# A change to a kernel

A Trainium2 kernel in raw Bass. Each change is traced through the code before it is run; then its result is given, and at the end why.

## The inputs

The reference program's inputs, by name, type and shape:

~~~text
x: float32 [1, 128, 256, 256]
L0_conv_x2d: float32 [1, 256, 256, 128]
L0_conv_norm_w: float32 [256]
L0_conv_norm_b: float32 [256]
L0_conv_qkv_w: float32 [768, 256]
L0_conv_x2d_w: float32 [8, 128]
L0_conv_gate_w: float32 [256, 256]
L0_conv_gate_b: float32 [256]
L0_conv_final_w: float32 [256, 256]
L0_conv_final_b: float32 [256]
L1_conv_w_in: float32 [768, 256]
L1_conv_b_in: float32 [768]
L1_conv_w_out: float32 [256, 256]
L1_conv_b_out: float32 [256]
~~~

## The kernel

This version passes the check below. Parts that the changes do not touch are left out, as marked.

~~~python
from contextlib import ExitStack
import numpy as np
import concourse.bass as bass
from concourse import mybir
F32 = mybir.dt.float32
F32R = mybir.dt.float32r
ALU = mybir.AluOpType
ACT = mybir.ActivationFunctionType
P = 128
ROWS, TOK, CH = 128, 256, 256
CB = CH // P
TB = TOK // P
GROUP = CH // 32
EPS = 1e-5
H0, D0 = 8, 32
HG = H0 * D0 // P
HPG = P // D0
PAIRS0 = H0 // 2
PAIR = 128
H1, D1 = 4, 64
HP = H1 // 2
BAND = 16
HALO = 32
WIN = P + HALO
SPAN = slice(P - HALO, P - HALO + 2 * WIN)
FAR = 1.0e30
HIGH, LOW = 0, 1
PRODUCTS = ((HIGH, HIGH), (LOW, HIGH), (HIGH, LOW))
UNROLL = 4
XSLOTS = 4
XCHUNK = 1024
QUAD = 32
JCHUNK = 2 * P // QUAD
class Row:
    def __init__(self, loop, base):
        self.loop, self.base = loop, base
    def __add__(self, n):
        return Row(self.loop, self.base + n)
    @property
    def exists(self):
        return self.loop is not None or 0 <= self.base < ROWS
    def times(self, per, plus=0, of=1):
        fixed = per * (self.base // of) + plus
        return fixed if self.loop is None else self.loop * (per * UNROLL // of) + fixed
    def tokens(self):
        return bass.ds(self.times(TOK), TOK)
def wait(eng, sem, value):
    if isinstance(value, int):
        if value > 0:
            eng.wait_ge(sem, value)
    else:
        eng.wait_ge(sem, value)
def over_rows(eng, before, after, body):
    for m in range(-before, UNROLL):
        body(Row(None, m))
    with eng.bass.Fori(0, ROWS // UNROLL - 2, engines=[eng.engine], hint_back_edge=True) as i:
        for k in range(UNROLL):
            body(Row(i, UNROLL + k))
    for m in range(ROWS - UNROLL, ROWS + after):
        body(Row(None, m))
def over_chunks(eng, count, body):
    body(lambda per, fixed: fixed, True)
    with eng.Fori(0, count // 2 - 2) as i:
        body(lambda per, fixed: i * per + (per + fixed), True)
    body(lambda per, fixed: (count // 2 - 1) * per + fixed, False)
def conv_preact_kernel(nc, xT, x_nat, pairT, w0_d, wf0_d, pair_w, vec0, w1_d, wf1_d, vec1, bv1, ident_d, group_d, band_d, x1T, outT):
    x_v = xT.rearrange("(c p) t -> p c t", p=P)
    x_tok_v = x_nat.rearrange("(b p) c -> p b c", p=P)
    x1_v = x1T.rearrange("(c p) t -> p c t", p=P)
    out_v = outT.rearrange("(c p) t -> p c t", p=P)
    with ExitStack() as ctx:
        def sb(name, shape, dt=F32):
            return ctx.enter_context(nc.sbuf_tensor(name, shape, dt))
        def sem(name):
            return ctx.enter_context(nc.semaphore(name))
        ident = sb("ident", [P, P])
        group_mean = sb("group_mean", [P, P])
        band = sb("band", [P, TB, WIN])
        w0 = sb("w0", [P, 2, CB, 4 * CH], F32R)
        wf0 = sb("wf0", [P, 2, CB, CH], F32R)
        pairw_sb = sb("pairw_sb", [P, QUAD])
        vec0_sb = sb("vec0_sb", [P, 4, CB])
        w1 = sb("w1", [P, 2, CB, 3 * CH], F32R)
        wf1 = sb("wf1", [P, 2, CB, CH], F32R)
        vec1_sb = sb("vec1_sb", [P, 3, CB])
        bv1_sb = sb("bv1_sb", [P, CH])
        minus_half = sb("minus_half", [P, CB])
        half_gate_b = sb("half_gate_b", [P, CB])
        b_q1 = sb("b_q1", [P, CB])
        gstat0 = sb("gstat0", [P, CB, ROWS * TOK // 512, 6])
        gstat1 = sb("gstat1", [P, CB, ROWS, 6])
        ch_mv = sb("ch_mv", [P, CB, 2])
# ... lines 93 to 104 left out
        neg_bias = sb("neg_bias", [P, TB, H0, TOK])
        x_sb = sb("x_sb", [P, XSLOTS, CB, TOK])
        x_tok = sb("x_tok", [P, 2, TB, CH])
        g_tok = sb("g_tok", [P, 2, TB, CH])
        g_sb = g_tok[:].rearrange("p r b c -> p r (b c)").rearrange("p r (c t) -> p r c t", c=CB)
        ln_st = sb("ln_st", [P, TB, 6])
        ln_mv = sb("ln_mv", [P, TB, 2])
        ln_var = sb("ln_var", [P, TB])
        ln_rstd = sb("ln_rstd", [P, TB])
        xn = sb("xn", [P, TB, CH])
        xnT = sb("xnT", [P, CB, TOK])
        src = sb("src", [P, 2, 2, CB, TOK], F32R)
        nqT = sb("nqT", [P, 2, 2, CB, TOK], F32R)
        kT = sb("kT", [P, 2, 2, CB, TOK], F32R)
        v_sb = sb("v_sb", [P, 4, TB, CH])
        gate = sb("gate", [P, 2, HG, TOK])
        prob = sb("prob", [P, H0, TB, TOK])
        row_min = sb("row_min", [P, H0, TB])
        row_sum = sb("row_sum", [P, H0, TB])
        row_inv = sb("row_inv", [P, H0, TB])
        probT = sb("probT", [P, HG, HPG, TB, TOK])
        att_sum = sb("att_sum", [P, HG, TOK])
        att = sb("att", [P, 2, HG, TOK], F32R)
        y_sb = sb("y_sb", [P, 2, CB, TOK])
        prob1 = prob[:].rearrange("p (r g a) b t -> p r g a b t", r=2, a=2)
        row_min1 = sb("row_min1", [P, 2, HP, 2, TB])
        row_sum1 = sb("row_sum1", [P, 2, HP, 2, TB])
        row_inv1 = sb("row_inv1", [P, 2, HP, 2, TB])
        probT1 = probT[:, :, 0:2].rearrange("p s a b t -> p s a (b t)")[:, :, :, 0:2 * WIN]
        stage = prob[:].rearrange("p h b t -> p (h b t)")
        sizes = (4 * CH, CH, 3 * CH)
        starts = (0, CB * 4 * CH, CB * 5 * CH)
        w0_in, wf0_in, w1_in = (stage[:, s0:s0 + CB * n].rearrange("p (c n) -> p c n", c=CB)
                                for s0, n in zip(starts, sizes))
        wf1_in = probT[:].rearrange("p s a b t -> p (s a b t)")[:, 0:CB * CH].rearrange("p (c n) -> p c n", c=CB)
        score = ctx.enter_context(nc.psum_tensor("score", [P, 4, TB, TOK], F32))
        turn = ctx.enter_context(nc.psum_tensor("turn", [P, 2 * TOK], F32))
        mix = ctx.enter_context(nc.psum_tensor("mix", [P, 2, TOK], F32))
        work = ctx.enter_context(nc.psum_tensor("work", [P, 2, 2, TOK], F32))
        consts_in = sem("consts_in")
# ... lines 145 to 184 left out
        k_done = [sem(f"k_done{n}") for n in range(2)]
        v_done = [sem(f"v_done{n}") for n in range(2)]
        gate_done = sem("gate_done")
        y_done = [sem(f"y_done{n}") for n in range(2)]
        y_stats = sem("y_stats")
        score_done = [sem(f"score_done{n}") for n in range(2)]
        min_done = [sem(f"min_done{n}") for n in range(2)]
        exp_done = [sem(f"exp_done{n}") for n in range(2)]
        inv_done = [sem(f"inv_done{n}") for n in range(2)]
        norm_done = [sem(f"norm_done{n}") for n in range(2)]
        turn_ps = [[sem(f"turn_ps{n}_{a}") for a in range(2)] for n in range(2)]
        turn_done = [[sem(f"turn_done{n}_{a}") for a in range(2)] for n in range(2)]
        mix_ps = [sem(f"mix_ps{n}") for n in range(2)]
        att_done = [sem(f"att_done{n}") for n in range(2)]
        prob1_clear = sem("prob1_clear")
        y_out = [[sem(f"y_out{n}_{s}") for s in range(2)] for n in range(2)]
        NXC = ROWS * TOK // XCHUNK
        XSTATS = CB * XCHUNK // 512
        NJC = TOK // JCHUNK
        pool_passed, act_passed, dve_passed, sp_passed, pe_passed = (
            sem(f"{e}_passed") for e in ("pool", "act", "dve", "sp", "pe"))
        def apart(eng, passed):
            eng.sem_inc(passed, 1)
        everything = slice(0, CH)
        weights = ((w0, w0_in, ((everything, -1.0), (slice(CH, 4 * CH), 1.0))),
                   (wf0, wf0_in, ((everything, 0.5),)),
                   (w1, w1_in, ((everything, -float(D1) ** -0.5), (slice(CH, 3 * CH), 1.0))),
                   (wf1, wf1_in, ((everything, 1.0),)))
        block = ctx.enter_context(nc.Block())
        @block.sync
        def _(sp):
            sp.wait_ge(pairw_clear, 1)
            for to, of in ((w0_in, w0_d), (wf0_in, wf0_d), (w1_in, w1_d), (wf1_in, wf1_d), (ident[:], ident_d),
                           (group_mean[:], group_d), (band[:], band_d), (pairw_sb[:, 0:H0], pair_w), (vec0_sb[:], vec0),
                           (vec1_sb[:], vec1)):
                sp.dma_start(to, of).then_inc(consts_in, 16)
            sp.dma_start(bv1_sb[:], bv1.broadcast_to([P, CH])).then_inc(consts_in, 16)
            def chunks(plus, more):
                for b in range(2):
                    wait(sp, x_chunk_used, plus(2 * XSTATS, XSTATS * (b - 1)))
                    apart(sp, sp_passed)
                    sp.dma_start(x_chunk[:, b], x_v[:, :, bass.ds(plus(2 * XCHUNK, b * XCHUNK), XCHUNK)]
                                 ).then_inc(x_chunk_in[b], 16)
            over_chunks(sp, NXC, chunks)
            def rows(n, of, to):
                def body(m):
                    if (m + -1).exists:
                        wait(sp, y_done[n], m.times(CB))
                        apart(sp, sp_passed)
                        sp.dma_start(to[:, :, (m + -1).tokens()], y_sb[:, (m.base - 1) % 2]
                                     ).then_inc(y_out[n][(m.base - 1) % 2], 16)
                    if (m + 3).exists and (m.loop is not None or m.base + 3 < ROWS):
                        slot = (m.base + 3) % XSLOTS
                        sp.dma_start(x_sb[:, slot], of[:, :, (m + 3).tokens()]).then_inc(x_in[n][slot], 16)
                        if n == 0:
                            wait(sp, g_done[0], (m + 3).times(1, -1))
                            apart(sp, sp_passed)
                            sp.dma_start(x_tok[:, (m.base + 3) % 2], x_tok_v[:, bass.ds((m + 3).times(TB), TB), :]
                                         ).then_inc(x_tok_in[(m.base + 3) % 2], 16)
                over_rows(sp, 3, 1, body)
                for s in range(2):
                    sp.wait_ge(y_out[n][s], 16 * ROWS // 2)
            rows(0, x_v, x1_v)
            rows(1, x1_v, out_v)
        @block.gpsimd
        def _(pool):
# ... lines 251 to 253 left out
            def power(n):
                pool.wait_ge(consts_set, 2)
                pool.wait_ge(gn_chain[n], 7)
                pool.tensor_tensor(gn_scale[n][:], gn_var[:], minus_half[:], ALU.pow).then_inc(gn_rstd[n], 1)
                pool.wait_ge(gn_ready[n], 1)
            power(0)
            pool.wait_ge(gn_row_done, 1)
            def body0(m):
                nxt, far = m + 1, m + 2
                def norms(r, g):
                    wait(pool, inv_done[0], r.times(PAIRS0, g + 1))
                    apart(pool, pool_passed)
                    for h in (2 * g, 2 * g + 1):
                        for ib in range(TB):
                            pool.tensor_scalar(prob[:, h, ib], prob[:, h, ib], row_inv[:, h, ib:ib + 1],
                                               1.0, ALU.mult, ALU.mult).then_inc(norm_done[0], 1)
                if m.exists:
                    norms(m, 1)
                if far.exists:
                    wait(pool, x_tok_in[m.base % 2], far.times(16, 16, of=2))
                    wait(pool, xn_done, m.times(TB, TB))
                    apart(pool, pool_passed)
                    g = g_tok[:, m.base % 2]
                    pool.tensor_tensor(g, x_tok[:, m.base % 2], gn_row[:, 0].unsqueeze(1).broadcast_to([P, TB, CH]),
                                       ALU.mult).then_inc(gn_scaled, 1)
                    wait(pool, gn_scaled, far.times(1, 1))
                    pool.tensor_tensor(g, g, gn_row[:, 1].unsqueeze(1).broadcast_to([P, TB, CH]), ALU.add
                                       ).then_inc(g_done[0], 1)
                if m.exists:
                    norms(m, 2)
                if far.exists:
                    wait(pool, ln_var_done, far.times(1, 1))
                    apart(pool, pool_passed)
                    pool.tensor_tensor(ln_rstd[:], ln_var[:], minus_half[:], ALU.pow).then_inc(ln_rstd_done, 1)
                if m.exists:
                    norms(m, 3)
                if nxt.exists:
                    norms(nxt, 0)
            over_rows(pool, 2, 0, body0)
            pool.wait_ge(turn_ps[0][1], PAIRS0 * ROWS)
            pool.memset(prob[:], 0.0).then_inc(prob1_clear, 1)
            power(1)
            def body1(m):
                far = m + 2
                def norms(r, g):
                    wait(pool, inv_done[1], r.times(HP, g + 1))
                    apart(pool, pool_passed)
                    for a in range(2):
                        for ib in range(TB):
                            w = prob1[:, r.base % 2, g, a, ib, ib * (TOK - WIN):ib * (TOK - WIN) + WIN]
                            pool.tensor_scalar(w, w, row_inv1[:, r.base % 2, g, a, ib:ib + 1], 1.0,
                                               ALU.mult, ALU.mult).then_inc(norm_done[1], 1)
                if m.exists:
                    norms(m, 0)
                if far.exists:
                    wait(pool, x_in[1][far.base % XSLOTS], far.times(16, 16, of=XSLOTS))
                    wait(pool, src_done[1], far.times(1, -1))
                    apart(pool, pool_passed)
                    for cb in range(CB):
                        ins = pool.tensor_scalar(g_sb[:, far.base % 2, cb], x_sb[:, far.base % XSLOTS, cb],
                                                 gn_scale[1][:, cb:cb + 1], gn_shift[1][:, cb:cb + 1],
                                                 ALU.mult, ALU.add)
                    ins.then_inc(g_done[1], 1)
                if m.exists:
                    norms(m, 1)
            over_rows(pool, 2, 0, body1)
        @block.tensor
        def _(pe):
            pe.wait_ge(consts_in, 16 * 11)
            def pair_bias(plus, more):
                for b in range(2):
                    wait(pe, pair_in[b], plus(16, 16))
                    wait(pe, bias_copied, plus(2, b - 1))
                    for n in range(P // QUAD):
                        ins = pe.matmul(score[n * QUAD:(n + 1) * QUAD, b].rearrange("p b t -> p (b t)"), pairw_sb[:],
                                        pair_chunk[:, b, 2 * n:2 * n + 2].rearrange("p j t -> p (j t)"),
                                        start=True, stop=True, skip_group_check=True)
                    ins.then_inc(bias_ps, 1)
                    wait(pe, bias_copied, plus(2, b + 1))
                    wait(pe, bias_done, plus(4, 2 * b - 2))
                    for n in range(2 * TB):
                        ins = pe.transpose(score[:, 2 + b, n // TB, n % TB * P:(n % TB + 1) * P],
                                           bias_rows[:, b, n * P:(n + 1) * P], ident[:])
                    ins.then_inc(bias_turned, 1)
            over_chunks(pe, NJC, pair_bias)
            def group_sums(n):
                pe.wait_ge(gn_chain[n], 2)
                pe.matmul(mix[:, 0, 0:CB], group_mean[:], ch_mv[:, :, 0], start=True, stop=True).then_inc(gn_ps[n], 1)
                pe.wait_ge(gn_chain[n], 6)
                pe.matmul(mix[:, 0, CB:2 * CB], group_mean[:], gn_sq[:], start=True, stop=True).then_inc(gn_ps[n], 1)
            group_sums(0)
            pe.wait_ge(gn_diag_set, 2 * CB)
            pe.matmul(turn[:], ones[:], gn_diag[:].rearrange("p n c q -> p (n c q)"), start=True, stop=True
                      ).then_inc(gn_row_ps, 1)
            pe.wait_ge(weights_set, sum(len(scales) for _, _, scales in weights))
            def project(out, w, cols, x):
                for cb in range(CB):
                    terms = [(kb, part) for kb in range(CB) for part in PRODUCTS]
                    for n, (kb, (of_w, of_x)) in enumerate(terms):
                        ins = pe.matmul(out[:, cb], w[:, of_w, kb, cols + cb * P:cols + (cb + 1) * P], x[:, of_x, kb],
                                        start=n == 0, stop=n == len(terms) - 1)
                return ins
            def project_tokens(out, w, cols, x):
                for tb in range(TB):
                    terms = [(kb, part) for kb in range(CB) for part in PRODUCTS]
                    for n, (kb, (of_w, of_x)) in enumerate(terms):
                        ins = pe.matmul(out[:, tb], x[:, of_x, kb, tb * P:(tb + 1) * P], w[:, of_w, kb, cols:cols + CH],
                                        start=n == 0, stop=n == len(terms) - 1)
                return ins
            def body0(m):
                last, nxt, far = m + -1, m + 1, m + 2
                x = src[:, nxt.base % 2]
                def scores(r, hg):
                    wait(pe, q_done[0], r.times(1, 1))
                    wait(pe, k_done[0], r.times(1, 1))
                    wait(pe, min_done[0], r.times(TB * H0, TB * HPG * hg))
                    for ib in range(TB):
                        for n, (of_q, of_k) in enumerate(PRODUCTS):
                            for h in range(HPG):
                                q = slice(h * D0, (h + 1) * D0)
                                ins = pe.matmul(score[:, h, ib], nqT[q, r.base % 2, of_q, hg, ib * P:(ib + 1) * P],
                                                kT[q, r.base % 2, of_k, hg], start=n == 0, stop=n == len(PRODUCTS) - 1)
                    ins.then_inc(score_done[0], 1)
                def turns(h):
                    wait(pe, norm_done[0], m.times(TB * H0, TB * (h + 1)))
                    if h % 2 == 0:
                        wait(pe, turn_done[0][1], m.times(PAIRS0, h // 2))
                    else:
                        wait(pe, turn_done[0][0], m.times(PAIRS0, h // 2 + 1))
                    for jb in range(TB):
                        for ib in range(TB):
                            ins = pe.transpose(turn[:, jb * TOK + ib * P:jb * TOK + (ib + 1) * P],
                                               prob[:, h, ib, jb * P:(jb + 1) * P], ident[:])
                    ins.then_inc(turn_ps[0][h % 2], 1)
                def mixes(r, hg):
                    wait(pe, v_done[0], r.times(1, 1))
                    wait(pe, att_sum_done, r.times(1, 0))
                    for a in range(2):
                        wait(pe, turn_done[0][a], r.times(PAIRS0, HPG // 2 * (hg + 1)))
                    for jb in range(TB):
                        for h in range(HPG):
                            c = (HPG * hg + h) * D0
                            ins = pe.matmul(mix[h * D0:(h + 1) * D0, hg], v_sb[:, r.base % 2, jb, c:c + D0],
                                            probT[:, hg, h, jb], start=jb == 0, stop=jb == TB - 1,
                                            skip_group_check=True)
                    ins.then_inc(mix_ps[0], 1)
                if m.exists:
                    scores(m, 1)
# ... lines 402 to 435 left out
                if far.exists:
                    wait(pe, xn_done, far.times(TB, TB))
                    wait(pe, v_done[0], nxt.times(1, 1))
                    for cb in range(CB):
                        for tb in range(TB):
                            ins = pe.transpose(work[:, 0, cb, tb * P:(tb + 1) * P],
                                               xn[:, tb, cb * P:(cb + 1) * P], ident[:])
                    ins.then_inc(t2_done, 1)
                if m.exists:
                    turns(6)
                if nxt.exists:
                    if last.exists:
                        wait(pe, y_done[0], last.times(CB, CB))
                    else:
                        wait(pe, k_done[0], nxt.times(1, 1))
                    project(work[:, 1], w0, 3 * CH, x).then_inc(gate_ps, 1)
                if m.exists:
                    turns(7)
            over_rows(pe, 2, 1, body0)
            group_sums(1)
            pe.wait_ge(y_done[0], CB * ROWS)
            pe.wait_ge(prob1_clear, 1)
            def body1(m):
                last, nxt = m + -1, m + 1
                x = src[:, nxt.base % 2]
                def scores(r, g):
                    wait(pe, q_done[1], r.times(HP, HP))
                    wait(pe, k_done[1], r.times(HP, HP))
                    wait(pe, min_done[1], r.times(4 * HP, 4 * (g + 1 - HP)))
                    for ib in range(TB):
                        j0 = ib * (TOK - WIN)
                        for n, (of_q, of_k) in enumerate(PRODUCTS):
                            for a in range(2):
                                q = slice(a * D1, (a + 1) * D1)
                                ins = pe.matmul(score[:, 2 * g + a, ib, 0:WIN],
                                                nqT[q, r.base % 2, of_q, g, ib * P:(ib + 1) * P],
                                                kT[q, r.base % 2, of_k, g, j0:j0 + WIN],
                                                start=n == 0, stop=n == len(PRODUCTS) - 1)
                                if ib == TB - 1 and n == len(PRODUCTS) - 1:
                                    ins.then_inc(score_done[1], 1)
                def turns(r, g, a):
                    wait(pe, norm_done[1], r.times(4 * HP, 4 * g + 2 * (a + 1)))
                    if a == 0:
                        wait(pe, turn_done[1][1], r.times(HP, g))
                    else:
                        wait(pe, turn_done[1][0], r.times(HP, g + 1))
                    apart(pe, pe_passed)
                    for n, (jb, ib) in enumerate(((1, 0), (1, 1), (0, 0), (0, 1))):
                        ins = pe.transpose(turn[:, n * P:(n + 1) * P], prob1[:, r.base % 2, g, a, ib, jb * P:(jb + 1) * P],
                                           ident[:])
                    ins.then_inc(turn_ps[1][a], 1)
                def mixes(r, g):
                    wait(pe, v_done[1], r.times(1, 1))
                    wait(pe, att_done[1], r.times(1, 0))
                    for a in range(2):
                        wait(pe, turn_done[1][a], r.times(HP, g + 1))
                    for jb in range(TB):
                        i0 = jb * (TOK - WIN)
                        for a in range(2):
                            c = (2 * g + a) * D1
                            ins = pe.matmul(mix[a * D1:(a + 1) * D1, g, i0:i0 + WIN], v_sb[:, r.base % 4, jb, c:c + D1],
                                            probT1[:, g, a, (1 - jb) * WIN:(2 - jb) * WIN], start=jb == 0, stop=jb == TB - 1,
                                            skip_group_check=True)
                    ins.then_inc(mix_ps[1], 1)
                if m.exists:
                    scores(m, 0)
                    scores(m, 1)
                if last.exists:
                    turns(last, 1, 0)
                if nxt.exists:
                    wait(pe, src_done[1], nxt.times(1, 1))
                    wait(pe, v_done[1], m.times(1, 1))
                    project(work[:, 0], w1, 0, x).then_inc(q_ps[1], 1)
                if last.exists:
                    turns(last, 1, 1)
                if nxt.exists:
                    wait(pe, y_done[1], m.times(CB, -CB))
                    project(work[:, 1], w1, CH, x).then_inc(k_ps[1], 1)
# ... lines 514 to 518 left out
                if nxt.exists:
                    wait(pe, q_done[1], nxt.times(HP, HP))
                    project_tokens(work[:, 0], w1, 2 * CH, x).then_inc(v_ps[1], 1)
                if m.exists:
                    turns(m, 0, 1)
                if last.exists:
                    wait(pe, att_done[1], last.times(1, 1))
                    if nxt.exists:
                        wait(pe, k_done[1], nxt.times(HP, HP))
                    else:
                        wait(pe, y_done[1], m.times(CB, -CB))
# ... lines 530 to 532 left out
        def _(act):
# ... lines 534 to 540 left out
            def pair_bias(plus, more):
                for b in range(2):
                    wait(act, bias_ps, plus(2, b + 1))
                    apart(act, act_passed)
                    if more:
                        act.dma_start(pair_chunk[:, b], pairT[:, bass.ds(plus(2 * JCHUNK, (b + 2) * JCHUNK), JCHUNK), :]
                                      ).then_inc(pair_in[b], 16)
                    wait(act, bias_turned, plus(2, b - 1))
                    act.activation(bias_rows[:, b], score[:, b].rearrange("p b t -> p (b t)"), ACT.Copy,
                                   scale=-float(D0) ** -0.5).then_inc(bias_copied, 1)
            over_chunks(act, NJC, pair_bias)
            def body0(m):
                last, nxt, far = m + -1, m + 1, m + 2
                def exps(r, h):
                    for ib in range(TB):
                        wait(act, min_done[0], r.times(TB * H0, TB * h + ib + 1))
                        act.activation(prob[:, h, ib], prob[:, h, ib], ACT.Exp, bias=row_min[:, h, ib:ib + 1],
                                       scale=-1.0, accum_out=row_sum[:, h, ib:ib + 1]).then_inc(exp_done[0], 1)
                def turn_copy(h):
                    wait(act, turn_ps[0][0], m.times(PAIRS0, h // 2 + 1))
                    wait(act, mix_ps[0], m.times(HG, h // HPG - 1))
                    act.copy(probT[:, h // HPG, h % HPG].rearrange("p b t -> p (b t)"), turn[:]).then_inc(turn_done[0][0], 1)
                if m.exists:
                    turn_copy(0)
                    exps(m, 4)
                    exps(m, 5)
                if nxt.exists:
                    wait(act, q_ps[0], nxt.times(1, 1))
                    act.copy(nqT[:, nxt.base % 2, HIGH], work[:, 0]).then_inc(q_high[0], 1)
                if last.exists:
                    wait(act, att_sum_done, last.times(1, 1))
                    wait(act, y_ps[0], last.times(1, 0))
                    act.copy(att[:, HIGH], att_sum[:]).then_inc(att_high[0], 1)
                if m.exists:
                    exps(m, 6)
                if nxt.exists:
                    wait(act, k_ps[0], nxt.times(1, 1))
                    act.copy(kT[:, nxt.base % 2, HIGH], work[:, 1]).then_inc(k_high[0], 1)
                if m.exists:
                    turn_copy(2)
                    exps(m, 7)
                if nxt.exists:
                    wait(act, v_ps[0], nxt.times(1, 1))
                    act.copy(v_sb[:, nxt.base % 2], work[:, 0]).then_inc(v_done[0], 1)
                if m.exists:
                    turn_copy(4)
# ... lines 587 to 596 left out
                                       ).then_inc(xnT_done, 1)
                if m.exists:
                    turn_copy(6)
                if nxt.exists:
                    exps(nxt, 3)
                    wait(act, gate_ps, nxt.times(1, 1))
                    wait(act, att_sum_done, nxt.times(1, -1))
                    for hg in range(HG):
                        act.activation(gate[:, nxt.base % 2, hg], work[:, 1, hg], ACT.Tanh, scale=0.5,
                                       bias=half_gate_b[:, hg:hg + 1]).then_inc(gate_done, 1)
            over_rows(act, 2, 1, body0)
            def body1(m):
                last, nxt = m + -1, m + 1
                def exps(g, a):
                    for ib in range(TB):
                        w = prob1[:, m.base % 2, g, a, ib, ib * (TOK - WIN):ib * (TOK - WIN) + WIN]
                        wait(act, min_done[1], m.times(4 * HP, 4 * g + 2 * a + ib + 1))
                        act.activation(w, w, ACT.Exp, bias=row_min1[:, m.base % 2, g, a, ib:ib + 1], scale=-1.0,
                                       accum_out=row_sum1[:, m.base % 2, g, a, ib:ib + 1]).then_inc(exp_done[1], 1)
                def turn_copy(r, g):
                    wait(act, turn_ps[1][0], r.times(HP, g + 1))
                    wait(act, mix_ps[1], r.times(HP, g + 1 - HP))
                    act.copy(probT1[:, g, 0], turn[:, SPAN]).then_inc(turn_done[1][0], 1)
                if m.exists:
                    exps(0, 0)
                if last.exists:
                    turn_copy(last, 1)
                if m.exists:
                    exps(0, 1)
                if nxt.exists:
                    wait(act, q_ps[1], nxt.times(1, 1))
                    for hp in range(HP):
                        act.activation(nqT[:, nxt.base % 2, HIGH, hp], work[:, 0, hp], ACT.Identity,
                                       bias=b_q1[:, hp:hp + 1]).then_inc(q_high[1], 1)
                if m.exists:
                    exps(1, 0)
                if nxt.exists:
                    wait(act, k_ps[1], nxt.times(1, 1))
                    for hp in range(HP):
                        act.activation(kT[:, nxt.base % 2, HIGH, hp], work[:, 1, hp], ACT.Identity,
                                       bias=vec1_sb[:, 1, hp:hp + 1]).then_inc(k_high[1], 1)
                if last.exists:
                    wait(act, mix_ps[1], last.times(HP, HP))
                    wait(act, y_ps[1], last.times(1, 0))
                    act.copy(att[:, HIGH], mix[:]).then_inc(att_high[1], 1)
                if m.exists:
                    turn_copy(m, 0)
                    exps(1, 1)
            over_rows(act, 1, 1, body1)
        @block.vector
        def _(dve):
            dve.wait_ge(consts_in, 16 * 11)
            dve.tensor_scalar(half_gate_b[:], vec0_sb[:, 2], 0.5, None, ALU.mult).then_inc(consts_set, 1)
            dve.tensor_scalar(b_q1[:], vec1_sb[:, 0], -float(D1) ** -0.5, None, ALU.mult)
            n = 0
            for w, w_in, scales in weights:
                for cols, scale in scales:
                    n += 1
                    dve.wait_ge(high_set, n)
                    dve.scalar_tensor_tensor(out=w[:, LOW, :, cols], in0=w_in[:, :, cols], scalar=scale,
                                             in1=w[:, HIGH, :, cols].bitcast(F32), op0=ALU.mult, op1=ALU.subtract
                                             ).then_inc(weights_set, 1)
            dve.wait_ge(consts_set, 2)
            def chunks(plus, more):
                for b in range(2):
                    wait(dve, x_chunk_in[b], plus(16, 16))
                    apart(dve, dve_passed)
                    for cb in range(CB):
                        for t in range(XCHUNK // 512):
# ... lines 666 to 668 left out
                    wait(dve, bias_turned, plus(2, b + 1))
                    apart(dve, dve_passed)
                    keys = bass.ds(plus(2 * JCHUNK, b * JCHUNK), JCHUNK)
                    for ib in range(TB):
# ... lines 673 to 676 left out
            def group_norm(n, stat):
                for cb in range(CB):
                    dve.bn_aggr(ch_mv[:, cb], stat[:, cb].rearrange("p n s -> p (n s)")).then_inc(gn_chain[n], 1)
                dve.wait_ge(gn_ps[n], 1)
                dve.tensor_copy(gn_mean[:], mix[:, 0, 0:CB]).then_inc(gn_chain[n], 1)
                dve.wait_ge(gn_chain[n], 3)
                dve.tensor_tensor(gn_dev[:], ch_mv[:, :, 0], gn_mean[:], ALU.subtract).then_inc(gn_chain[n], 1)
# ... lines 684 to 687 left out
                dve.wait_ge(gn_ps[n], 2)
                dve.tensor_scalar(gn_var[:], mix[:, 0, CB:2 * CB], EPS, None, ALU.add).then_inc(gn_chain[n], 1)
                dve.wait_ge(gn_rstd[n], 1)
                dve.scalar_tensor_tensor(out=gn_shift[n][:], in0=gn_mean[:], scalar=-1.0, in1=gn_scale[n][:],
# ... lines 692 to 695 left out
            for n, of in enumerate((gn_scale[0], gn_shift[0])):
                for cb in range(CB):
                    dve.tensor_scalar(gn_diag[:, n, cb], ident[:], of[:, cb:cb + 1], None, ALU.mult).then_inc(gn_diag_set, 1)
            dve.wait_ge(gn_row_ps, 1)
            dve.tensor_copy(gn_row[:].rearrange("p n c -> p (n c)"), turn[:]).then_inc(gn_row_done, 1)
            dve.wait_ge(bias_done, TB * NJC)
            def split(n, m, x):
                dve.tensor_copy(src[:, m.base % 2, HIGH], x).then_inc(src_high[n], 1)
                wait(dve, src_high[n], m.times(1, 1))
                dve.tensor_tensor(src[:, m.base % 2, LOW], x, src[:, m.base % 2, HIGH].bitcast(F32), ALU.subtract
                                  ).then_inc(src_done[n], 1)
            def residual(n, last, bank, bias):
                wait(dve, y_ps[n], last.times(1, 1))
                wait(dve, y_out[n][last.base % 2], last.times(16, 0, of=2))
                if n == 0:
                    wait(dve, x_in[n][last.base % XSLOTS], last.times(16, 16, of=XSLOTS))
                    apart(dve, dve_passed)
                for ob in range(CB):
                    dve.scalar_tensor_tensor(out=y_sb[:, last.base % 2, ob], in0=work[:, bank, ob], scalar=bias[:, ob:ob + 1],
                                             in1=x_sb[:, last.base % XSLOTS, ob], op0=ALU.add, op1=ALU.add
                                             ).then_inc(y_done[n], 1)
            def body0(m):
                last, nxt, far = m + -1, m + 1, m + 2
                def mins(r, h):
                    wait(dve, score_done[0], r.times(HG, h // HPG + 1))
                    wait(dve, turn_ps[0][h % 2], r.times(PAIRS0, h // 2 + 1 - PAIRS0))
                    apart(dve, dve_passed)
                    for ib in range(TB):
                        dve.tensor_tensor_reduce(prob[:, h, ib], score[:, h % HPG, ib], neg_bias[:, ib, h],
                                                 1.0, 3.0e38, ALU.add, ALU.min, row_min[:, h, ib:ib + 1]
                                                 ).then_inc(min_done[0], 1)
                def inverse(r, g):
                    wait(dve, exp_done[0], r.times(TB * H0, 2 * TB * (g + 1)))
                    dve.reciprocal(row_inv[:, 2 * g:2 * g + 2], row_sum[:, 2 * g:2 * g + 2]).then_inc(inv_done[0], 1)
                def turn_copy(h):
                    wait(dve, turn_ps[0][1], m.times(PAIRS0, h // 2 + 1))
                    wait(dve, mix_ps[0], m.times(HG, h // HPG - 1))
                    dve.tensor_copy(probT[:, h // HPG, h % HPG].rearrange("p b t -> p (b t)"), turn[:]
                                    ).then_inc(turn_done[0][1], 1)
# ... lines 735 to 738 left out
                if last.exists:
                    wait(dve, mix_ps[0], last.times(HG, HG))
                    wait(dve, gate_done, last.times(HG, HG))
                    wait(dve, att_done[0], last.times(1, 0))
# ... lines 743 to 794 left out
                if last.exists:
                    for ob in range(CB):
                        wait(dve, y_done[0], last.times(CB, ob + 1))
                        apart(dve, dve_passed)
                        at = slice(last.base, last.base + 1) if last.loop is None else bass.ds(last.times(1), 1)
                        dve.bn_stats(gstat1[:, ob, at], y_sb[:, last.base % 2, ob]).then_inc(y_stats, 1)
                if far.exists:
                    wait(dve, xnT_done, far.times(CB, CB))
                    wait(dve, gate_ps, far.times(1, -1))
                    split(0, far, xnT[:])
                if m.exists:
                    turn_copy(7)
            over_rows(dve, 2, 1, body0)
            dve.wait_ge(y_stats, CB * ROWS)
            group_norm(1, gstat1)
            dve.wait_ge(prob1_clear, 1)
            def body1(m):
                last, nxt, far = m + -1, m + 1, m + 2
                def mins(g):
                    for a in range(2):
                        wait(dve, score_done[1], m.times(2 * HP, 2 * g + a + 1))
                        wait(dve, turn_ps[1][a], m.times(HP, g + 1 - 2 * HP))
                        apart(dve, dve_passed)
                        for ib in range(TB):
                            j0 = ib * (TOK - WIN)
                            dve.tensor_tensor_reduce(prob1[:, m.base % 2, g, a, ib, j0:j0 + WIN],
                                                     score[:, 2 * g + a, ib, 0:WIN], band[:, ib], 1.0, 3.0e38,
                                                     ALU.add, ALU.min, row_min1[:, m.base % 2, g, a, ib:ib + 1]
                                                     ).then_inc(min_done[1], 1)
                def inverse(g):
                    wait(dve, exp_done[1], m.times(4 * HP, 4 * (g + 1)))
                    dve.reciprocal(row_inv1[:, m.base % 2, g], row_sum1[:, m.base % 2, g]).then_inc(inv_done[1], 1)
                def turn_copy(r, g):
                    wait(dve, turn_ps[1][1], r.times(HP, g + 1))
                    wait(dve, mix_ps[1], r.times(HP, g + 1 - HP))
                    dve.tensor_copy(probT1[:, g, 1], turn[:, SPAN]).then_inc(turn_done[1][1], 1)
                def low(to, at, bias, done):
                    for hp in range(HP):
                        dve.scalar_tensor_tensor(out=to[:, nxt.base % 2, LOW, hp], in0=work[:, at, hp],
                                                 scalar=bias[:, hp:hp + 1], in1=to[:, nxt.base % 2, HIGH, hp].bitcast(F32),
                                                 op0=ALU.add, op1=ALU.subtract).then_inc(done, 1)
                if (last + -1).exists:
                    residual(1, last + -1, 1, vec1_sb[:, 2])
                if m.exists:
                    mins(0)
                    mins(1)
                    inverse(0)
                if last.exists:
                    turn_copy(last, 1)
                if nxt.exists:
                    wait(dve, q_high[1], nxt.times(HP, HP))
                    low(nqT, 0, b_q1, q_done[1])
                    wait(dve, k_high[1], nxt.times(HP, HP))
                    low(kT, 1, vec1_sb[:, 1], k_done[1])
                if last.exists:
                    wait(dve, att_high[1], last.times(1, 1))
                    dve.tensor_tensor(att[:, LOW], mix[:], att[:, HIGH].bitcast(F32), ALU.subtract
                                      ).then_inc(att_done[1], 1)
                if far.exists:
                    wait(dve, g_done[1], far.times(1, 1))
                    wait(dve, v_ps[1], far.times(1, -1))
                    split(1, far, g_sb[:, far.base % 2])
                if m.exists:
                    inverse(1)
                if nxt.exists:
                    wait(dve, v_ps[1], nxt.times(1, 1))
                    dve.tensor_tensor(v_sb[:, nxt.base % 4], work[:, 0], bv1_sb[:].unsqueeze(1).broadcast_to([P, TB, CH]),
                                      ALU.add).then_inc(v_done[1], 1)
                if m.exists:
                    turn_copy(m, 0)
            over_rows(dve, 2, 2, body1)
def channels(v):
    return np.asarray(v).reshape(CB, P).T
def rows_first(w, cols):
    return np.ascontiguousarray(np.asarray(w).reshape(CB, P, cols).transpose(1, 0, 2))
def kernel(**inputs):
# ... lines 871 to 882 left out
    queries = c[:, None, None] + P * np.arange(TB)[None, :, None]
# ... lines 884 to 904 left out
    aps = {n: nc.dram_tensor(n, v.shape, F32, kind="ExternalInput").ap() for n, v in arrays.items()}
    aps["x1T"] = nc.dram_tensor("x1T", (CH, ROWS * TOK), F32, kind="Internal").ap()
    aps["outT"] = nc.dram_tensor("outT", (CH, ROWS * TOK), F32, kind="ExternalOutput").ap()
# ... lines 908 to 912 left out
~~~

## The check

Each version is built for the chip and then run in the instruction-level simulator with its race detector on. The run must end, and the outputs must be finite and agree with the reference within bounds. A version can fail by a data race, a semaphore race, a deadlock, NaN or inf, wrong values, a read of memory that it has not written, or a refusal by the build. The simulator fills memory that was never written with NaN and refuses most reads of bytes that still belong to an earlier tile.

## Change 1, to the kernel above

~~~diff
--- before.py
+++ after.py
@@ -22,7 +22,8 @@
 BAND = 16
 HALO = 32
 WIN = P + HALO
-SPAN = slice(P - HALO, P - HALO + 2 * WIN)
+EDGE = 2 * HALO
+SPAN = slice(0, TOK + EDGE)
 FAR = 1.0e30
 HIGH, LOW = 0, 1
 PRODUCTS = ((HIGH, HIGH), (LOW, HIGH), (HIGH, LOW))
@@ -74,6 +75,7 @@
         def sem(name):
             return ctx.enter_context(nc.semaphore(name))
         ident = sb("ident", [P, P])
+        ident_edge = sb("ident_edge", [P, EDGE])
         group_mean = sb("group_mean", [P, P])
         band = sb("band", [P, TB, WIN])
         w0 = sb("w0", [P, 2, CB, 4 * CH], F32R)
@@ -117,6 +119,7 @@
         nqT = sb("nqT", [P, 2, 2, CB, TOK], F32R)
         kT = sb("kT", [P, 2, 2, CB, TOK], F32R)
         v_sb = sb("v_sb", [P, 4, TB, CH])
+        v_edge = sb("v_edge", [P, 2, CH])
         gate = sb("gate", [P, 2, HG, TOK])
         prob = sb("prob", [P, H0, TB, TOK])
         row_min = sb("row_min", [P, H0, TB])
@@ -197,6 +200,7 @@
         mix_ps = [sem(f"mix_ps{n}") for n in range(2)]
         att_done = [sem(f"att_done{n}") for n in range(2)]
         prob1_clear = sem("prob1_clear")
+        v_edge_done = sem("v_edge_done")
         y_out = [[sem(f"y_out{n}_{s}") for s in range(2)] for n in range(2)]
         NXC = ROWS * TOK // XCHUNK
         XSTATS = CB * XCHUNK // 512
@@ -291,10 +295,11 @@
                     norms(nxt, 0)
             over_rows(pool, 2, 0, body0)
             pool.wait_ge(turn_ps[0][1], PAIRS0 * ROWS)
+            pool.memset(v_edge[EDGE:P], 0.0)
             pool.memset(prob[:], 0.0).then_inc(prob1_clear, 1)
             power(1)
             def body1(m):
-                far = m + 2
+                nxt, far = m + 1, m + 2
                 def norms(r, g):
                     wait(pool, inv_done[1], r.times(HP, g + 1))
                     apart(pool, pool_passed)
@@ -316,6 +321,13 @@
                     ins.then_inc(g_done[1], 1)
                 if m.exists:
                     norms(m, 1)
+                if nxt.exists:
+                    wait(pool, v_done[1], nxt.times(1, 1))
+                    wait(pool, mix_ps[1], nxt.times(HP, -HP))
+                    apart(pool, pool_passed)
+                    pool.tensor_copy(v_edge[0:HALO, nxt.base % 2], v_sb[0:HALO, nxt.base % 4, 1]).then_inc(v_edge_done, 1)
+                    pool.tensor_copy(v_edge[HALO:EDGE, nxt.base % 2], v_sb[P - HALO:P, nxt.base % 4, 0]
+                                     ).then_inc(v_edge_done, 1)
             over_rows(pool, 2, 0, body1)
         @block.tensor
         def _(pe):
@@ -455,6 +467,7 @@
             group_sums(1)
             pe.wait_ge(y_done[0], CB * ROWS)
             pe.wait_ge(prob1_clear, 1)
+            pe.transpose(turn[:, TOK:TOK + P], prob[:, 0, 0, 0:P], ident[:])
             def body1(m):
                 last, nxt = m + -1, m + 1
                 x = src[:, nxt.base % 2]
@@ -480,22 +493,25 @@
                     else:
                         wait(pe, turn_done[1][0], r.times(HP, g + 1))
                     apart(pe, pe_passed)
-                    for n, (jb, ib) in enumerate(((1, 0), (1, 1), (0, 0), (0, 1))):
-                        ins = pe.transpose(turn[:, n * P:(n + 1) * P], prob1[:, r.base % 2, g, a, ib, jb * P:(jb + 1) * P],
-                                           ident[:])
-                    ins.then_inc(turn_ps[1][a], 1)
+                    for ib in range(TB):
+                        pe.transpose(turn[:, ib * P:(ib + 1) * P], prob1[:, r.base % 2, g, a, ib, ib * P:(ib + 1) * P],
+                                     ident[:])
+                    near = prob1[:, r.base % 2, g, a].rearrange("p b t -> p (b t)")[:, EDGE:2 * TOK]
+                    near = near.rearrange("p (b t) -> p b t", b=TB)[:, :, EDGE:EDGE + HALO]
+                    pe.transpose(turn[0:EDGE, TOK:TOK + EDGE], near, ident_edge[:]).then_inc(turn_ps[1][a], 1)
                 def mixes(r, g):
                     wait(pe, v_done[1], r.times(1, 1))
                     wait(pe, att_done[1], r.times(1, 0))
                     for a in range(2):
                         wait(pe, turn_done[1][a], r.times(HP, g + 1))
-                    for jb in range(TB):
-                        i0 = jb * (TOK - WIN)
+                    wait(pe, v_edge_done, r.times(2, 2))
+                    terms = [(v_sb[:, r.base % 4, jb], slice(jb * P, (jb + 1) * P), slice(jb * P, (jb + 1) * P))
+                             for jb in range(TB)] + [(v_edge[:, r.base % 2], slice(P - HALO, P + HALO), slice(TOK, TOK + EDGE))]
+                    for n, (v, queries, of) in enumerate(terms):
                         for a in range(2):
                             c = (2 * g + a) * D1
-                            ins = pe.matmul(mix[a * D1:(a + 1) * D1, g, i0:i0 + WIN], v_sb[:, r.base % 4, jb, c:c + D1],
-                                            probT1[:, g, a, (1 - jb) * WIN:(2 - jb) * WIN], start=jb == 0, stop=jb == TB - 1,
-                                            skip_group_check=True)
+                            ins = pe.matmul(mix[a * D1:(a + 1) * D1, g, queries], v[:, c:c + D1], probT1[:, g, a, of],
+                                            start=n == 0, stop=n == len(terms) - 1, skip_group_check=True)
                     ins.then_inc(mix_ps[1], 1)
                 if m.exists:
                     scores(m, 0)
@@ -646,6 +662,8 @@
         @block.vector
         def _(dve):
             dve.wait_ge(consts_in, 16 * 11)
+            dve.tensor_copy(ident_edge[:, 0:HALO], ident[:, P - HALO:P])
+            dve.tensor_copy(ident_edge[:, HALO:EDGE], ident[:, 0:HALO])
             dve.tensor_scalar(half_gate_b[:], vec0_sb[:, 2], 0.5, None, ALU.mult).then_inc(consts_set, 1)
             dve.tensor_scalar(b_q1[:], vec1_sb[:, 0], -float(D1) ** -0.5, None, ALU.mult)
             n = 0
~~~

### Trace

1. The diff, hunk by hunk.
 - Constants: `EDGE = 64`, `SPAN = slice(0, 320)`; SPAN is used by both body1 `turn_copy`s on `turn` (512 fp32, one bank).
 - New SBUF: `ident_edge` [128,64] (256 B), `v_edge` [128,2,256] (2048 B); new semaphore `v_edge_done`.
 - Pool: `memset(v_edge[EDGE:P])` before the `prob` memset; in body1 two copies into `v_edge` per row, each incrementing `v_edge_done`.
 - PE: one extra transpose into `turn[:, 256:384]` before body1; `turns` now has two full transposes plus one edge transpose; `mixes` has three terms.
 - DVE: two copies fill `ident_edge` at the start.

2. Geometry of the scores. WIN=160, TOK-WIN=96. Query block ib=0 writes `prob1` keys 0:160; ib=1 writes keys 96:256. The rest of `prob1` is zero from the memset. Old code: jb=0 takes keys 0..127 for both blocks. BAND=16, so queries 96..127 need keys 128..159 at most (in fact up to 143), and queries 128..159 need keys 96..127. Does dropping the other cross-block products lose weight? For ib=0 and key ≥128, queries below 112 are outside the band, with `FAR` added in `band`; exp gives zero. The old code already dropped queries below 96 for jb=1. Nothing is lost.

3. The `near` view. `prob1[:, r, g, a]` is [P, b=2, t=256], flat 512. Slice 64:512 has 448 elements, split b=2 gives 224 each, then `[64:96]`. For b=0: flat 64+64=128..159, which is ib=0, keys 128..159. For b=1: 64+224+64=352..383, which is ib=1, keys 96..127. Both are the cross blocks. As an operand it is [128, 2, 32] with steps 224 and 1, all on dim 0 partitions. The slice `[EDGE:EDGE+HALO]` stays inside 224.

4. The edge transpose. `out = in.T @ identity`, with in = near [K=128 queries, M=64], moving `ident_edge` [128, 64]. `ident_edge[:, 0:32] = ident[:, 96:128]`, `[:, 32:64] = ident[:, 0:32]`. Output row r (key slot), column c: c<32 gives near[96+c, r]; c≥32 gives near[c-32, r].
 - Rows 0..31 (ib=0 keys 128..159): columns 0..31 are queries 96..127, right; columns 32..63 are queries 0..31 of block 0 against keys 128..159, which are banded out: exp(−FAR…) = 0.
 - Rows 32..63 (ib=1 keys 96..127): columns 32..63 are queries 128..159, right; columns 0..31 are block 1 queries 224..255 against keys 96..127, also outside the band, zero.
 These columns are multiplied into queries 96..159 of `mix`: column c ↔ query 96+c. c<32 → 96..127; c≥32 → 128..159. Consistent.

5. Is a transpose with a non-square moving operand legal? The Trainium skill page on TensorE describes transpose as a matmul with the data as one operand and identity as the other. Which operand is stationary decides the shape: output [64,64] either way. If the data is stationary (in.T @ identity), K=128, M=64, N=64. If the data were moving, out = identity-stationary.T @ in would be [64 × 64] in row/column swap, giving no transpose, so `in_` is stationary. The permutation matrix is a column selection of the identity. Would a hardware pass-through transpose ignore identity values? With `is_transpose` fp32 data, a simulator might compute in.T @ identity, or check that identity is square: the builder might require identity of shape [K,K] with out [M,K]. Output is [64,64], identity [128,64], in [128,(2,32)]. The skill gives the formula `out = in.T @ identity` and no square requirement. Formula applied: right result. The rest of the risk remains on the builder.

6. PSUM bits. The edge transpose writes `turn[0:64, 256:320]`. Copy reads `turn[:, 0:320]` on all 128 partitions. Partitions 64..127 of 256:320 come from the added `pe.transpose(turn[:, TOK:TOK+P], prob[:,0,0,0:P])`, after `prob1_clear`, so zeros. fp32 transposes overwrite, and clearing bits does not clear data, so the zeros stay. Rows 64..127 of `probT1[..., 256:320]` are thus 0, and `v_edge[64:128]` is 0: product finite.

7. Is that extra transpose ordered? It writes `turn` after body0; last body0 reader is `turn_copy(7)` on DVE, and ACT's `turn_copy(6)`. PE waited on `y_done[0] ≥ CB*ROWS`, which follows `mix_ps` of the last row, which needed `turn_done[0][a]` for every pair. Ordered. Its own completion before the DVE/ACT reads: the later turn transposes on PE increment `turn_ps[1]`, and matmuls complete in program order. It reads `prob` cleared by Pool; `mins` on DVE then overwrites `prob1[0]` with (g=0,a=0), i.e. `prob[:,0]`, keys 0:160, after `wait score_done[1] ≥ 1`. PE's transpose precedes `scores` in PE order, and `score_done[1]` comes from a later matmul; in-order completion covers the WAR.

8. `probT1` width. It is `[:, :, :, 0:2*WIN]` = 320; SPAN is 320. Slices 0:128, 128:256, 256:320 fit. `turn` columns ib*128 hold keys ib block transposed: rows keys ib*128+p, columns queries ib*128+q. Term jb uses `v_sb[..., jb]` and queries jb block. Right.

9. `mixes` accumulation. Terms: n=0 writes queries 0:128 start=True; n=1 writes 128:256 start=False; n=2 writes 96:160 start=False stop=True. Per a, output partitions are 64a..64a+63: two quadrants each. n=0 clears the bank bits on those quadrants and sets columns of queries 0:128. n=1 finds bits clear for 128:256, overwrites. n=2 adds at 96..159. But `mix` is [P,2,256] fp32 = 2048 B, one bank, with g=0 and g=1 halves. g=1's start clears g=0's bits after g=0's group is finished; data kept. Each g group completes in one call. The old code likewise relied on a start that covers 0:160 and a second term over 96:256. Fine.

10. `v_edge` contents. Slots 0..31: `v_sb[0:32, …,1]` = keys 128..159; slots 32..63: `v_sb[96:128, …,0]` = keys 96..127. They match near's rows 0..31 and 32..63. The second copy reads partitions 96..127 and writes 32..63 on Pool. Each core serves 16 native partitions of an operand; is a shifted start legal? Starts are 0/32/96, 32-aligned, with 32 partitions. The input quadrant differs from the output's; the engine's hold rule speaks only of VectorE, and the skill states no ban on this.
 The memset starts at partition 64 with 64 partitions; an aligned start.

11. Semaphore `v_edge_done`: two increments per row, wait `r.times(2,2)`: row 0 → 2, row r → 2r+2. Both increments from one engine. Could row r+1's first copy complete before row r's second? Pool's queue is FIFO. Pool row order: nxt for m=-2 is -1 (absent), m=-1 gives row 0, m=ROWS-2 gives the last row. over_rows(pool,2,0) ends at m=ROWS-1, nxt=ROWS absent. Total 2·ROWS.
 In the loop, `nxt.base` for k=3 is UNROLL+4=8: parity and %4 fine.

12. WAR on `v_edge` slot: row nxt overwrites slot of row nxt-2. Wait `mix_ps[1] ≥ nxt.times(2,-2)` = 2·nxt−2 = all mixes of rows ≤ nxt−2. Closed. Does `mix_ps[1]` reach that without Pool? PE's mixes(nxt-2) needs earlier v_edge and norms of row nxt−2, all earlier on Pool.
 Deadlock cycle: Pool at end of m waits for `v_done[1]` of nxt=m+1, which DVE produces in body m after `inverse(1)`, `g_done[1]` far, and `v_ps`. `g_done` far is emitted by Pool in the same m before the wait. DVE's `inverse(1)` of m needs exps(1,1), needing ACT's `turn_copy(m,0)`, needing `turns(m,0,0)`, needing norms(m,0): Pool emitted earlier. `v_ps[nxt]` on PE comes after `turns(last,...)` and `turns(m,0,0)`, whose norms are earlier. `mix_ps` ≥ 2m: mixes of row m−1, in PE body m, need att_done and `turns(last,1,·)` with norms(m−1,1), done. No cycle. For m=-1, `v_done[1]` row 0 needs g_done rows 0 and 1: Pool emits far at m=-2 (row 0) and m=-1 (row 1) before. PE `wait(v_edge_done)` in mixes(m-1), or mixes(m,0) in later bodies, is for rows Pool handled at m−1 or earlier. Closed.

13. WAR on `v_sb`: 4 slots; DVE writes row nxt slot while Pool may read row nxt−4. DVE at body m has waited `g_done[1]` far=m+2, which Pool emits in its body m, after the copies at the end of body m−1 (row m). Does later issue imply completed copies? GpSimd FIFO plus per-core behaviour: core k starts its share of the next instruction when its share finishes, but the `g_done` instruction completes only when all eight cores are done, each after its share of the copies. Row nxt−4's copies are far earlier. Closed. A race detector uses the same Pool order.

14. Memset `v_edge[64:128]` carries no increment; the next memset incs `prob1_clear`, which completes on all cores, and PE waits `prob1_clear ≥ 1`. `ident_edge` copies on DVE: no increment; then `half_gate_b` inc's `consts_set`. PE's first read of `ident_edge` is much later, after `weights_set`, a later DVE completion. The copies read `ident` after `consts_in ≥ 176`.

15. Space. Growth 2304 B per partition. Printed large buffers: w0 16384, wf0 4096, w1 12288, wf1 4096, neg_bias 16384, x_sb 8192, x_tok 4096, g_tok 4096, xn and xnT 4096, src/nqT/kT 24576, v_sb 8192, gate 4096, prob 16384, probT 16384, att_sum 2048, att 4096, y_sb 4096, gstat0 with ROWS*TOK/512=64: 3072, gstat1 6144, band 1280, ident and group_mean 1024, bv1 1024: near 166 KB, plus unseen lines 93 to 104. Under about 208 KiB unless those exceed 40 KB; the total cannot be formed.

16. Bank conflicts: the edge transpose writes `turn` under the same `turn_done` waits; PE's previous reader copies are complete. The `turn_copy` waits on `turn_ps`, now on the last transpose only. ACT reads `turn` a=0, DVE a=1, alternating by these waits.

17. Weighing. Values, counters and lifetimes agree. The riskiest new access is the read of `turn[64:128, 256:320]`, closed by `pe.transpose(turn[:, TOK:TOK + P], prob[:, 0, 0, 0:P], ident[:])`. The remaining doubt is the edge transpose's rectangular `ident_edge` in step 5: the formula in the Trainium skill's TensorE page gives right values, while a build check on its shape is unseen. The forecast is a pass.

Verdict before the run: it passes the check (chance of passing: 69 in 100).

### Result

The version was refused by the build.

~~~text
AssertionError: matmul: the stationary operand (lhsT) lowers to [[4096, 128], [224, 2], [1, 32]], which must be a [K, M] pattern with exactly one free dimension (got 3 dims including the partition dim); slice or rearrange lhsT so its free dims merge (the compiler back end: "RHS AP can only have one free dimension")
  line 547, in _: over_rows(pe, 1, 1, body1)
  line 56, in over_rows: body(Row(None, m))
  line 534, in body1: turns(m, 0, 0)
  line 501, in turns: pe.transpose(turn[0:EDGE, TOK:TOK + EDGE], near, ident_edge[:]).then_inc(turn_ps[1][a], 1)
~~~

## Trying a fix

The message refuses the stationary operand `near` of the edge transpose, reached from `turns(m, 0, 0)`. It lowers to [[4096, 128], [224, 2], [1, 32]]: 128 partitions, then two free dimensions, where one is allowed. The change's two `near` lines set this off. They cut flat 64:512 into halves of 224 and keep 32 columns of each, flat 128..159 and 352..383. Runs of 32 that start 224 apart cannot merge. A repair has to supply each run as its own stationary operand, 32 wide, into partitions 0..31 and 32..63 of `turn`. Fixing this at the operand keeps `v_edge`, `probT1` and `mixes`. A matmul serves, since `pair_bias` already writes 32-partition outputs with matmuls. The stationary operands in `mixes` and the other printed transposes have one free dimension.

~~~diff
--- before.py
+++ after.py
@@ -497,7 +497,10 @@
                         pe.transpose(turn[:, ib * P:(ib + 1) * P], prob1[:, r.base % 2, g, a, ib, ib * P:(ib + 1) * P],
                                      ident[:])
-                    near = prob1[:, r.base % 2, g, a].rearrange("p b t -> p (b t)")[:, EDGE:2 * TOK]
-                    near = near.rearrange("p (b t) -> p b t", b=TB)[:, :, EDGE:EDGE + HALO]
-                    pe.transpose(turn[0:EDGE, TOK:TOK + EDGE], near, ident_edge[:]).then_inc(turn_ps[1][a], 1)
+                    for ib in range(TB):
+                        j0 = P - ib * HALO
+                        ins = pe.matmul(turn[ib * HALO:(ib + 1) * HALO, TOK:TOK + EDGE],
+                                        prob1[:, r.base % 2, g, a, ib, j0:j0 + HALO], ident_edge[:],
+                                        start=True, stop=True, skip_group_check=True)
+                    ins.then_inc(turn_ps[1][a], 1)
                 def mixes(r, g):
                     wait(pe, v_done[1], r.times(1, 1))
~~~

Each stationary operand is now [128, 32] with unit step: keys 128..159 for `ib` 0 and 96..127 for `ib` 1. The outputs fill the same 64 rows, and `turn_ps` still rises once, on the last product. Each product starts and stops at once and accumulates nothing, so the flag copied from `pair_bias` hides no open group. No space is added. Remaining risks are the output at partition 32 and a race hidden by the refusal; both seem small. Chance of passing: 80 in 100.

The patched version failed with a data race.

~~~text
RaceCondition: Serialization hazard (Pool instruction with Q7 core 0 writing SBUF partitions 64-79 then Pool instruction with Q7 core 4 writing SBUF partitions 64-79): the earlier instruction is Pool instruction #2442 and engine Pool is only synchronized with Pool instructions through #2441 when the current instruction issues; two Q7 cores both reading, or both writing, the same 16 SBUF partitions at the same time can corrupt data and hang the Pool engine (seen on trn2 hardware). Make the Pool engine wait for the earlier instruction's completion before it issues the current one.
Earlier instruction:
I-846 :  PL Memset wait:S[turn_ps0_1]>=512 out=[dt.float32@v_edge_set+32768:[[512, 64], [1, 512]]] mode=Const constant=0 
Current instruction:
I-847 :  PL Memset out=[dt.float32@prob_set:[[4096, 128], [1, 4096]]] mode=Const constant=0  update:S[prob1_clear]++1
~~~

### A second try, on top of the first

The first fault is gone: the build now accepts the edge products, and the run shows a race that the refusal hid. In I-846, `pool.memset(v_edge[EDGE:P], 0.0)` starts at partition 64, so Q7 core 0 writes 64-79. I-847, the `prob` memset, follows without a wait and has core 4 write 64-79. A memset of all `v_edge` gives both the same cores. The second `v_edge` copy has the same slip: cores 0 and 1 read partitions 96-127 and write 32-63, while `norms` and the `g_sb` instructions use cores 6 and 7, and 2 and 3, there. `apart` increments a semaphore but waits for no completion. A repair must wait for the preceding Pool instruction (`norm_done[1]`, or `g_done[1]` at m=-1) and, afterwards, for `v_edge_done`.

~~~diff
--- before.py
+++ after.py
@@ -296,5 +296,5 @@
             over_rows(pool, 2, 0, body0)
             pool.wait_ge(turn_ps[0][1], PAIRS0 * ROWS)
-            pool.memset(v_edge[EDGE:P], 0.0)
+            pool.memset(v_edge[:], 0.0)
             pool.memset(prob[:], 0.0).then_inc(prob1_clear, 1)
             power(1)
@@ -325,8 +325,13 @@
                     wait(pool, v_done[1], nxt.times(1, 1))
                     wait(pool, mix_ps[1], nxt.times(HP, -HP))
+                    if m.exists:
+                        wait(pool, norm_done[1], m.times(4 * HP, 4 * HP))
+                    else:
+                        wait(pool, g_done[1], far.times(1, 1))
                     apart(pool, pool_passed)
                     pool.tensor_copy(v_edge[0:HALO, nxt.base % 2], v_sb[0:HALO, nxt.base % 4, 1]).then_inc(v_edge_done, 1)
                     pool.tensor_copy(v_edge[HALO:EDGE, nxt.base % 2], v_sb[P - HALO:P, nxt.base % 4, 0]
                                      ).then_inc(v_edge_done, 1)
+                    wait(pool, v_edge_done, nxt.times(2, 2))
             over_rows(pool, 2, 0, body1)
         @block.tensor
~~~

Row m raises `norm_done[1]` by 8, so the wait for 8m+8 covers its last `norms`; at m=-1 the last Pool instruction is the one that brings `g_done[1]` to 2. The wait for 2·nxt+2 ends both copies before later full-width work. All three counts come from Pool instructions already issued, so no deadlock follows. Between the copies no two cores share partitions on the same side. A further hidden race elsewhere is the main risk. Chance of passing: 83 in 100.

The patched version passed the check.

The run confirms the whole patch, not each hunk alone; it was not run on a chip. It cures both faults. It gives up the single edge transpose and some Pool overlap: the first copy needs no `norm_done[1]` wait. "A repair has to supply each run as its own stationary operand" is too strong, since adjacent runs would merge. So is "A repair must wait for the preceding Pool instruction": another engine could make the copies.

## Why change 1 failed

The build's rule decides the first fault: outside `perf_mode=DoubleRow`, a stationary operand has to lower to one free dimension besides its partitions, so its free dims must merge into one. The old `turns` kept it, because every transpose took one plain slice of `prob1`.

The second rule concerns Pool. Q7 cores are counted from the operand's start partition, and consecutive Pool instructions do not hold the cores to each other. Two cores that both read, or both write, the same 16 partitions at the same time can corrupt data and hang the engine, and the change's `v_edge` memset and the `prob` memset after it allow this on partitions 64-79. The printed Pool instructions of the old version started at partition 0, so each core kept its own partitions.

On a chip. The build refuses this version, so no program exists and nothing reaches a chip.

The trace in hindsight. The forecast was wrong. Step 3 wrote the pattern down correctly and accepted it because every partition came from dim 0. That is the rule for partitions, and it says nothing about how many free dimensions a stationary operand may have. Step 5 then settled that `near` is the stationary operand, but spent its doubt on the rectangular identity. Putting the two steps together gave the question that decides the case. The unchanged code hinted at it, since its printed stationary operands have one free run, such as `prob[:, h, ib, jb * P:(jb + 1) * P]`.

Step 10 took each core to serve its native 16 partitions and passed the memset for its aligned start. Both miss the count from the operand's start partition. Step 14 asked only whether the memsets would be complete for PE, not whether they were safe beside each other. The second run shows that this was a fault. The patched version also orders the shifted second copy; whether that copy would have failed without the new waits was not run.

Step 11 argued the order of the increments from "FIFO" alone. The order does hold, by what step 13 says: each core takes its shares in order, and an instruction completes only when all eight cores are done.

To carry over. When a change builds a view by slicing and rearranging and passes it to a transpose or as lhsT, write its [step, count] list and check that the free dims merge into one; two blocks of 32 at a step of 224 do not. When it adds a Pool instruction that starts past partition 0, count the cores from that start and compare them, reads with reads and writes with writes, with those of every Pool instruction that can run beside it. Where different cores meet on the same 16 partitions, the later instruction has to wait for the earlier one's completion.
